# A change to a kernel

A Trainium2 kernel in raw Bass. Each change is traced through the code before it is run; then its result is given, and at the end why.

## The inputs

From the reference program:

~~~python
kernel_name = 'mk_conv_preact_d2_conv_nchw64_956b12'
_drawn_inputs = setup_inputs
def setup_inputs(seed: int = 0):
    np.random.seed(seed)
    _w = jnp.asarray
    def _rec_inputs():
        import jax
        import jax.numpy as jnp
        _gk = jax.random.key(seed)
        x = -7.109e-05 + 0.9999 * jax.random.normal(jax.random.fold_in(_gk, 1), (16, 64, 256, 256), jnp.float32)
        return x
    x = _rec_inputs()
    def _L0_conv_setup():
        import jax, jax.numpy as jnp
        import numpy as np
        N_HEADS = 4
        key = jax.random.key(seed)
        k1, k2, k3 = jax.random.split(key, 3)
        x = jax.random.normal(k1, (16, 64, 256, 256), dtype=jnp.float32)
        weight_re = jax.random.normal(k2, (4, 16, 16, 32, 17), dtype=jnp.float32) * 0.01
        weight_im = jax.random.normal(k3, (4, 16, 16, 32, 17), dtype=jnp.float32) * 0.01
        bias = jnp.zeros((64, 1, 1), dtype=jnp.float32)
        return {'x': x, 'weight_re': weight_re, 'weight_im': weight_im, 'bias': bias}
    _L0_conv_all = _L0_conv_setup()
    _L0_conv_in = {k: v for k, v in _L0_conv_all.items() if k in ('weight_re', 'weight_im', 'bias', )}
    del _L0_conv_all
    def _L1_conv_setup():
        import jax, jax.numpy as jnp
        import numpy as np
        B, C, H, W = (64, 64, 64, 64)
        EPS = 1e-05
        key = jax.random.key(seed)
        k1, k2 = jax.random.split(key)
        xs = 0.5 * jax.random.normal(k1, (B, C - 1, H, W), dtype=jnp.float32)
        x0 = jnp.sqrt(1.0 + jnp.sum(xs * xs, axis=1, keepdims=True))
        x = jnp.concatenate([x0, xs], axis=1)
        gamma = 0.5 + jax.random.uniform(k2, (C - 1,), dtype=jnp.float32)
        beta = 0.05 * jax.random.normal(jax.random.fold_in(key, 7), (C - 1,), dtype=jnp.float32)
        return {'x': x, 'gamma': gamma, 'beta': beta}
    _L1_conv_all = _L1_conv_setup()
    _L1_conv_in = {k: v for k, v in _L1_conv_all.items() if k in ('gamma', 'beta', )}
    del _L1_conv_all
    return {
        "x": x,
        "L0_conv_weight_re": _L0_conv_in["weight_re"],
        "L0_conv_weight_im": _L0_conv_in["weight_im"],
        "L0_conv_bias": _L0_conv_in["bias"],
        "L1_conv_gamma": _L1_conv_in["gamma"],
        "L1_conv_beta": _L1_conv_in["beta"],
    }
def setup_inputs(seed=0):
    import zlib
    import numpy as np
    out = dict(_drawn_inputs(seed))
    spreads = {'L0_conv_bias': (0.0, 0.1)}
    factors = {'L0_conv_weight_re': 6.432, 'L0_conv_weight_im': 6.292, 'L1_conv_beta': 2.694}
    for name, (base, spread) in spreads.items():
        noise = np.random.default_rng([zlib.crc32(name.encode()), seed]).standard_normal(out[name].shape)
        drawn = base * np.exp(spread * noise) if base else spread * noise
        out[name] = jnp.asarray(drawn.astype(out[name].dtype))
    for name, factor in factors.items():
        out[name] = (out[name] * factor).astype(out[name].dtype)
    return out
~~~

## The kernel

This version passes the check below. Parts that the changes do not touch are left out, as marked.

~~~python
import concourse.bass as bass
from concourse import mybir
from contextlib import ExitStack
FP32 = mybir.dt.float32
BF16 = mybir.dt.bfloat16
ALU = mybir.AluOpType
ACT = mybir.ActivationFunctionType
AX_X = mybir.AxisListType.X
C, H, W = 64, 256, 256
N = H * W
HALF = N // 2
HEADS, CI = 4, 16
# ... lines 13 to 18 left out
MAP_AT, MAP_STEP = 2, 4
MAP_ROWS = (((0, 0), (1, 0), (3, 0)), ((0, 1), (1, 1)), ((2, 0),))
def constants():
# ... lines 22 to 27 left out
    cols = np.arange(W).reshape(2, 128).T
# ... lines 29 to 66 left out
    for a, at in enumerate((12, 18)):
        for part, rows in enumerate(MAP_ROWS):
            for slot, again in rows:
                for s in range(2):
                    m[MAP_AT + MAP_STEP * (16 * a + 4 * slot + 2 * s + again), at + 2 * part + s] = 1.0
    c["misc"] = m
    return {k: np.ascontiguousarray(v, dtype=np.float32) for k, v in c.items()}
def is_at(b, n):
    return isinstance(b, int) and b == n
class Sync:
    def __init__(self, sp, met):
        self.sp, self.met, self.dma_start, self.Fori = sp, met, sp.dma_start, sp.Fori
    def wait_ge(self, sem, value):
        if not isinstance(value, int):
            value = self.sp.to_reg(value)
            self.sp.wait_ge(self.met, 16)
        self.sp.wait_ge(sem, value)
class Chain:
    def __init__(self, eng, sem):
        self.eng, self.sem, self.done, self.reg = eng, sem, 0, None
    def inc(self, ins):
        ins.then_inc(self.sem, 1)
        self.done += 1
# ... lines 90 to 103 left out
def stage_a(nc, ctx, io, B, keep):
    x, spec, stats, wmix, bias, cst = io["x"], io["spec"], io["stats"], io["wmix"], io["bias"], io["cst"]
    by_c = io["by_c"]
    sem = lambda n: ctx.enter_context(nc.semaphore("a_" + n))
    NX = 4
    Q = C // 8
    x_v = x.rearrange("b (h q i) (p j) w -> b q i p h (j w)", h=HEADS, i=2, p=128)
# ... lines 111 to 123 left out
    with ExitStack() as mem:
        sb = lambda n, s, d=FP32: mem.enter_context(nc.sbuf_tensor("a_" + n, s, d))
        ps = lambda n, s: mem.enter_context(nc.psum_tensor("a_" + n, s, FP32))
        xt = [keep["x"][:, TB * k:TB * k + TB].rearrange("p (h i w) -> p h i w", h=HEADS, i=2) for k in range(NX)]
# ... lines 128 to 139 left out
        sq = sb("sq", [128, Q, HEADS])
        sqk = sb("sqk", [128, Q, HEADS])
# ... lines 142 to 159 left out
        def _(sp):
# ... lines 161 to 163 left out
            def load(b, q):
                if not (isinstance(b, int) and 8 * b + q < NX):
                    sp.wait_ge(rows_mm, b * 16 + 2 * (q - NX) + 2)
                    sp.wait_ge(sq_done, b * 32 + 4 * (q - NX + 1))
                for i in range(2):
                    sp.dma_start(xt[q % NX][:, :, i], x_v[b, q, i]).then_inc(x_in[q % NX], 16)
            for q in range(2):
                load(0, q)
            for i, (t, name) in enumerate(consts[2:]):
                sp.dma_start(t[:], cst[name]).then_inc(const_in, 16)
            for h in range(HEADS):
                sp.dma_start(bias_t[KX * h:KX * h + KX], bias[CI * h:CI * h + CI].unsqueeze(0).to_broadcast((KX, CI))).then_inc(const_in, 16)
            for q in range(2, Q):
                load(0, q)
                if q == 3:
                    sp.dma_start(wm[:].rearrange("p o a n -> p (o a n)"), wmix).then_inc(w_in, 16)
            for q in range(Q):
                load(1, q)
            load_constants_b(sp, io, keep)
            with sp.Fori(2, B) as b:
                for q in range(Q):
                    load(b, q)
# ... lines 186 to 193 left out
        def _(pe):
# ... lines 195 to 271 left out
            with pe.Fori(2, B) as b:
# ... lines 273 to 284 left out
        def _(act):
# ... lines 286 to 332 left out
            with act.Fori(1, B) as b:
# ... lines 334 to 342 left out
        def _(dve):
# ... lines 344 to 352 left out
            def mix(q, waited=None):
                over = xh[:].rearrange("p k n -> p (k n)").unsqueeze(1).to_broadcast((128, 4, CI * M2))
# ... lines 355 to 358 left out
            def finish(b):
                bc = lambda k: mode_w[:, k].unsqueeze(1).to_broadcast((128, CI, M2))
# ... lines 361 to 369 left out
            def second_norm(b):
# ... lines 371 to 389 left out
                two = lambda a: a.unsqueeze(2).to_broadcast((128, 8, 2))
# ... lines 391 to 398 left out
            def first_norm(b):
                dve.wait_ge(sums_mm, b + 1)
                parts = t2[:].rearrange("p i m -> p (i m)")[:, 0:32].rearrange("p (q h) -> p q h", h=4)
                ch.inc(V.tensor_tensor(parts, p_sums[:, 0:32].rearrange("p (q h) -> p q h", h=4),
                                       misc[:, 0:4].unsqueeze(1).to_broadcast((128, 8, 4)), ALU.mult))
# ... lines 404 to 411 left out
            def start(b):
# ... lines 413 to 416 left out
                ch.inc(V.tensor_tensor(xh[:].rearrange("p k (g j) -> p g j k", j=4), xk[:].rearrange("p i m -> p (i m)").rearrange("p (g j k) -> p g j k", j=4, k=KY),
                                       row(22, 8).unsqueeze(2).unsqueeze(3).to_broadcast((128, 8, 4, KY)), ALU.mult))
# ... lines 419 to 421 left out
                ch.step(V.tensor_tensor(dcs, dcs, row(7, 8).unsqueeze(2).to_broadcast((128, 8, 2)), ALU.add))
# ... lines 423 to 447 left out
            with dve.Fori(2, B - 1) as b:
# ... lines 449 to 461 left out
        def _(pool):
            P = nc.gpsimd
            def first_rstd(b):
                pool.wait_ge(var1_ready, b + 1)
                P.tensor_tensor(sm[:, 22, 0:8], sm[:, 21, 0:8], sm[:, 24, 0:8], ALU.pow).then_inc(rstd1_ready, 1)
            def second_rstd(b):
                pool.wait_ge(var2_ready, b * 2 + 2)
                P.tensor_tensor(st[:, 0], st[:, 3], sm[:, 24], ALU.pow).then_inc(st_ready, 1)
                pool.wait_ge(st_ready, b * 2 + 1)
                P.tensor_tensor(st[:, 2], st[:, 3], st[:, 0], ALU.mult).then_inc(st_ready, 1)
# ... lines 472 to 484 left out
            P.memset(sm[:, 24], -0.5).then_inc(powers, 1)
            pool.wait_ge(powers, 1)
            first_rstd(0)
            with pool.Fori(1, B) as b:
# ... lines 489 to 502 left out
TB = 4096
TC = 2048
def tiles_b(x):
    return x.rearrange("b c h w -> b (c h w)").rearrange("b (p t n) -> b t p n", p=128, t=HALF // TB)
def load_constants_b(sp, io, keep):
    row = lambda a: a.unsqueeze(0).to_broadcast((128, C))
# ... lines 509 to 513 left out
def load_means_b(sp, nc, io, keep):
# ... lines 515 to 517 left out
    sp.dma_start(k["mrow"][:], macc.unsqueeze(0).to_broadcast((128, C))).then_inc(keep["mean_in"], 16)
    with nc.allow_non_contiguous_dma(reason="a hundred scalars, one to a partition"):
        for s in range(2):
            sp.dma_start(k["mcol"][s::2, :], macc.unsqueeze(1)).then_inc(keep["mean_in"], 16)
    for n, name in enumerate(("rcol", "mmcol")):
        for s in range(2):
            sp.dma_start(k[name][s::2, :], col[n]).then_inc(keep["mean_in"], 16)
def tiles_c(x):
    return x.rearrange("b c h w -> b (c h w)").rearrange("b (p t n) -> b t p n", p=128, t=HALF // TC)
def stage_b(nc, ctx, io, B, keep):
    x, spec, stats, bias, cst = io["x"], io["spec"], io["stats"], io["bias"], io["cst"]
    sem = lambda n: ctx.enter_context(nc.semaphore("b_" + n))
    NX, T = 4, HALF // TB
    HD = 128
    x_v = tiles_b(x)
    x0_v = x.rearrange("b c (q j r) w -> b c j q (r w)", j=4, r=2)
    dense_v = lambda a: a.rearrange("b s (k j n) -> b j (s k) n", j=4, n=512)
    maps_v = io["maps"].rearrange("b (q s) (k j n) -> b j (s k) q n", s=2, j=4, n=512)
    x_in, bc_in = keep["bx_in"], keep["bc_in"]
    setup, w_ready = sem("setup"), [sem(f"w_ready{k}") for k in range(2)]
    pow_done, mean_ready = sem("pow_done"), sem("mean_ready")
    al_mm, al_read, ls_read, x10_ready = sem("al_mm"), sem("al_read"), sem("ls_read"), sem("x10_ready")
    x0_in, sp_in = sem("x0_in"), sem("sp_in")
    v_ready, z_mm, z_sb, y_mm = sem("v_ready"), sem("z_mm"), sem("z_sb"), sem("y_mm")
    chain = sem("chain")
    squares_ready, roots, logs, dsum_ready = sem("squares_ready"), sem("roots"), sem("logs"), sem("dsum_ready")
    e_ready, maps_ready, maps_out, beta_out, dmap_out = sem("e_ready"), sem("maps_ready"), sem("maps_out"), sem("beta_out"), sem("dmap_out")
# ... lines 545 to 551 stand in the diff
        ps = lambda n, s: mem.enter_context(nc.psum_tensor("b_" + n, s, FP32))
        xt = [keep["x"][:, TB * k:TB * k + TB] for k in range(NX)]
        misc, ones, idft_h, idft_w, gb, brow, grow, btrow = (keep["b"][n] for n in ("misc", "ones", "idft_h", "idft_w", "gb", "brow", "grow", "btrow"))
        srow = keep["z0"][:].rearrange("p i c -> p (i c)")[:, 0:B * 3 * C].rearrange("p (b s c) -> p b s c", b=B, s=3)
        mrow, mcol, rcol, mmcol = (keep["b"][n] for n in ("mrow", "mcol", "rcol", "mmcol"))
        msr, gbrow, tmp = sb("msr", [128, C]), sb("gbrow", [128, C]), sb("tmp", [128, C])
        minus1 = sb("minus1", [128, 1])
        sc = sb("sc", [128, 16])
        arow, lrow = sb("arow", [128, B, C]), sb("lrow", [128, B, C])
        aw, awc = sb("aw", [128, B + 2, 2, 2]), sb("awc", [128, 2, 2, 47])
        ac, lc, q2, q3, dsum = sb("ac", [128, B]), sb("lc", [128, B]), sb("q2", [128, B]), sb("q3", [128, B]), sb("dsum", [128, B])
        ys_flat = keep["ys"][:].rearrange("p c m -> p (c m)")
        v1, v2 = (ys_flat[:, B * C * k:B * C * k + B * C].rearrange("p (b c) -> p b c", c=C) for k in range(2))
        vp = [sb(f"vp{k}", [128, B, C], BF16) for k in range(3)]
        uw = sb("uw", [64, B, C, 3])
        spt = sb("spt", [64, C, YS])
        prod = sb("prod", [64, C, M2])
        vm = sb("vm", [128, 3, M2])
        zs = sb("zs", [M2, 3, H])
        dn = sb("dn", [128, 8, 512])
        x0d, al, t1, t2, w1, w2, dist, beta = (dn[:, k] for k in range(8))
        dmap = sb("dmap", [128, 3, 512])
        coef, lmap, x10 = (dmap[:, k] for k in range(3))
        junk = sb("junk", [128, 512], BF16)
        maps = sb("maps", [128, 8, 512], BF16)
        p_al = [ps(f"p_al{k}", [128, 512]) for k in range(2)]
        p_ls = [ps(f"p_ls{k}", [128, 512]) for k in range(2)]
        p_y = [ps(f"p_y{k}", [128, 512]) for k in range(2)]
        p_z, p_zl = ps("p_z", [128, 512]), ps("p_zl", [128, 512])
        z0_banks = (p_z, p_zl, p_al[0], p_ls[0])
        block = mem.enter_context(nc.Block())
        @block.sync
        def _(sp):
            sp = Sync(sp, mean_in)
            row = lambda a, n: a.unsqueeze(0).to_broadcast((128, n))
            sp.dma_start(srow[:].rearrange("p b s c -> p (b s c)"), row(stats.rearrange("b s h i -> (b s h i)"), B * 3 * C)).then_inc(c2_in, 16)
            def load(b, t):
                if not (is_at(b, 0) and t < NX):
                    sp.wait_ge(al_mm, b * T + t - NX + 1)
# ... lines 591 to 603 stand in the diff
            sp.dma_start(keep["idft"][0:64].rearrange("p a b c -> p (a b c)"), cst["idft_c"]).then_inc(keep["pre_in"], 16)
# ... lines 605 to 610 stand in the diff
                pe.wait_ge(x_in[t % NX], b * (16 * T // NX) + (t // NX) * 16 + 16)
                if t == 0 and not (is_at(b, 0) or is_at(b, 1)):
                    pe.wait_ge(al_read, b - 1)
                    pe.wait_ge(ls_read, b - 1)
                for half in range(2):
                    k = 2 * t + half
                    for kind, out in enumerate((p_al[par], p_ls[par])):
                        for j in range(4):
                            at = 2048 * half + 512 * j
                            last = nc.tensor.matmul(out[32 * j:32 * j + 32, :], awc[:, par, kind, 15 - k:47 - k], xt[t % NX][:, at:at + 512],
                                                    start=(k == 0), stop=False, skip_group_check=True)
                last.then_inc(al_mm, 1)
            def layer_rows(b):
                pe.wait_ge(v_ready, b * 3 + 3)
                if not is_at(b, 0):
                    pe.wait_ge(z_sb, b * 2)
                for q in range(2):
                    nc.tensor.matmul(p_z[0:M2, 256 * q:256 * q + 256], vm[:, q], idft_h[:], start=True, stop=True)
                nc.tensor.matmul(p_zl[0:M2, 0:H], vm[:, 2], idft_h[:], start=True, stop=True).then_inc(z_mm, 1)
            def layer_cols(b, par):
                pe.wait_ge(z_sb, b * 2 + 2)
                if not (is_at(b, 0) or is_at(b, 1)):
                    pe.wait_ge(x10_ready, b - 1)
                for r in range(2):
                    nc.tensor.matmul(p_y[par][:, 256 * r:256 * r + 256], zs[:, 1, HD * r:HD * r + HD], idft_w[0:M2], start=True, stop=True)
                for q, out in ((0, p_al[par]), (2, p_ls[par])):
                    for r in range(2):
                        last = nc.tensor.matmul(out[:, 256 * r:256 * r + 256], zs[:, q, HD * r:HD * r + HD], idft_w[0:M2],
                                                start=False, stop=False, skip_group_check=True)
                last.then_inc(y_mm, 1)
            def entry(b, par):
                pe.wait_ge(w_ready[par], b + 2 - par)
                for t in range(T):
                    contract(b, t, par)
                    if t == T - 3:
                        layer_rows(b)
                    if t == T - 2:
                        layer_cols(b, par)
            def modes_part_0(part):
                if part > 3:
                    pe.wait_ge(z0_sb, part - 3)
                for c in range(8):
                    for at in range(2):
                        last = nc.tensor.matmul(z0_banks[part % 4][64 * at:64 * at + YS, 64 * c:64 * c + 64], keep["ys"][:, 8 * part + c], keep["idft"][:, 0, at], start=True, stop=True)
                last.then_inc(z0_mm, 1)
            pe.wait_ge(bc_in, BC_IN)
            pe.wait_ge(setup, 6)
            entry(0, 0)
            entry(1, 1)
            with pe.Fori(2, B - 1, 2) as b:
# ... lines 661 to 666 stand in the diff
            pe.wait_ge(al_read, B - 1)
            pe.wait_ge(ls_read, B - 1)
            for part in range(4):
                modes_part_0(part)
            pe.wait_ge(var_in, 1)
            pe.wait_ge(x10_ready, B - 1)
            nc.tensor.matmul(p_y[0][:, 0:1], ones[:], sc[:, 8:9], start=True, stop=True).then_inc(var_mm, 1)
            for part in range(4, 8):
                modes_part_0(part)
        @block.scalar
        def _(act):
            S = nc.scalar
            def copy_z(b):
                act.wait_ge(z_mm, b + 1)
                if not is_at(b, 0):
                    act.wait_ge(y_mm, b)
                S.activation(zs[:, 0:2].rearrange("m q h -> m (q h)"), p_z[0:M2, :], ACT.Copy).then_inc(z_sb, 1)
                S.activation(zs[:, 2], p_zl[0:M2, 0:H], ACT.Copy).then_inc(z_sb, 1)
            def distances(b):
                act.wait_ge(squares_ready, b * 2 + 1)
                S.activation(w1[:], t1[:], ACT.Sqrt, bias=minus1[:]).then_inc(roots, 1)
                act.wait_ge(squares_ready, b * 2 + 2)
                S.activation(w2[:], t2[:], ACT.Sqrt).then_inc(roots, 1)
                act.wait_ge(e_ready, b + 1)
                S.activation(dist[:], t1[:], ACT.Ln).then_inc(logs, 1)
                act.wait_ge(logs, b + 1)
                if not is_at(b, 0):
                    act.wait_ge(dsum_ready, b)
                S.activation(junk[:], dist[:], ACT.Square, accum_out=dsum[:, b:b + 1] if isinstance(b, int) else dsum[:, bass.ds(b, 1)]).then_inc(dsum_ready, 1)
            def entry(b):
                copy_z(b)
                distances(b)
            act.wait_ge(setup, 6)
            entry(0)
            with act.Fori(1, B) as b:
                entry(b)
            for part in range(8):
                act.wait_ge(z0_mm, part + 1)
                S.activation(keep["z0"][:, :, 16 * part:16 * part + 16].rearrange("m i (c s) -> m i c s", s=2),
                             z0_banks[part % 4][:].rearrange("m (c i s) -> m i c s", c=8, s=2), ACT.Copy).then_inc(z0_sb, 1)
        @block.gpsimd
        def _(pool):
            P = nc.gpsimd
            def load_modes(b):
                if not is_at(b, 0):
                    pool.wait_ge(v_ready, b * 3)
                for k in range(2):
                    pool.dma_start(spt[KX * k:KX * k + KX].rearrange("k (h i) m -> k h (i m)", h=HEADS),
                                   spec[b, k].rearrange("(h k) n -> k h n", h=HEADS)).then_inc(sp_in, 16)
            def store_urows(b):
                pool.wait_ge(v_ready, b * 3 + 3)
                with nc.allow_non_contiguous_dma(reason="three words of each channel"):
                    pool.dma_start(spec[b].rearrange("r (h k) (i m) -> r h k i m", k=KX, m=YS)[:, :, 0, :, M2:YS],
                                   uw[0::32, b].rearrange("r (h i) t -> r h i t", h=HEADS)).then_inc(uw_out, 16)
            def load_dense(b):
                if not is_at(b, 0):
                    pool.wait_ge(x10_ready, b)
                for j in range(4):
                    pool.dma_start(x0d[32 * j:32 * j + 32], x0_v[b, 0, j]).then_inc(x0_in, 16)
            def store_dense(b):
                pool.wait_ge(maps_ready, b + 1)
                for j in range(4):
                    at = slice(32 * j, 32 * j + 32)
                    pool.dma_start(maps_v[b, j], maps[at]).then_inc(maps_out, 16)
                    pool.dma_start(dense_v(io["bmap"])[b, j], beta[at]).then_inc(beta_out, 16)
                pool.dma_start(io["dmap"][b], dmap[:].rearrange("p m n -> p (m n)")).then_inc(dmap_out, 16)
            def entry(b, last=False):
                if not last:
                    load_modes(b + 1)
                store_urows(b)
                load_dense(b)
                store_dense(b - 1)
            P.memset(sc[:, 12:13], -0.5).then_inc(setup, 1)
            P.memset(sc[:, 13:14], 0.5).then_inc(setup, 1)
            P.memset(minus1[:], -1.0).then_inc(setup, 1)
            load_modes(0)
            pool.wait_ge(setup, 6)
            pool.wait_ge(mean_ready, 1)
            P.tensor_tensor(sc[:, 3:4], sc[:, 2:3], sc[:, 12:13], ALU.pow).then_inc(pow_done, 1)
            pool.wait_ge(aw_ready, 4)
            for b in range(2):
                P.tensor_copy(awc[:, b, :, 15:47:16], aw[:, b]).then_inc(w_ready[b], 2)
            load_modes(1)
            load_dense(0)
            pool.wait_ge(uw_ready, 1)
            store_urows(0)
            entry(1)
# ... lines 754 to 762 stand in the diff
            pool.wait_ge(dmap_out, B * 16)
        @block.vector
        def _(dve):
            V = nc.vector
            ch = Chain(dve, chain)
            s1 = lambda k: sc[:, k:k + 1]
            over_b = lambda a: a.unsqueeze(1).to_broadcast((128, B, C))
            def combine(b):
                dve.wait_ge(sp_in, b * 32 + 32)
                over_m = lambda a: a.unsqueeze(2).to_broadcast((64, C, M2))
                ch.step(V.tensor_tensor(prod[:], spt[:, :, 0:M2], over_m(arow[0:64, b]), ALU.mult))
                if not is_at(b, 0):
                    dve.wait_ge(z_mm, b)
                V.tensor_reduce(vm[0:64, 0], prod[:].rearrange("p c m -> p m c"), AX_X, ALU.add).then_inc(v_ready, 1)
                V.tensor_copy(vm[0:64, 1], spt[:, 0, 0:M2]).then_inc(v_ready, 1)
                dve.wait_ge(v_ready, b * 3 + 2)
                ch.step(V.tensor_tensor(prod[:], spt[:, :, 0:M2], over_m(lrow[0:64, b]), ALU.mult))
                V.tensor_reduce(vm[0:64, 2], prod[:].rearrange("p c m -> p m c"), AX_X, ALU.add).then_inc(v_ready, 1)
                dve.wait_ge(v_ready, b * 3 + 3)
            def col(a, b):
                return a[:, b:b + 1] if isinstance(b, int) else a[:, bass.ds(b, 1)]
            def dense(b, par):
                dve.wait_ge(x0_in, b * 64 + 64)
                dve.wait_ge(y_mm, b + 1)
                dve.wait_ge(al_mm, b * T + T)
# ... lines 788 to 847 left out
            dve.wait_ge(mean_in, MEAN_IN)
# ... lines 849 to 860 left out
            for s in range(2):
                mask = misc[:, 8 + s:9 + s].to_broadcast((128, B))
                V.scalar_tensor_tensor(out=aw[:, 0:B, 0, s], in0=rcol[:], scalar=mcol[:], in1=mask, op0=ALU.mult, op1=ALU.mult).then_inc(aw_ready, 1)
                V.scalar_tensor_tensor(out=aw[:, 0:B, 1, s], in0=keep["cols"][:, :, 0], scalar=gb[:, 1:2], in1=mask, op0=ALU.mult, op1=ALU.mult).then_inc(aw_ready, 1)
            ch.inc(V.memset(uw[:], 0.0))
# ... lines 866 to 871 left out
            ch.inc(V.tensor_scalar(keep["k"][:, 3:4], s1(6), 1.0, None, ALU.add))
            ch.step(V.tensor_tensor(tmp[:], gbrow[:], msr[:], ALU.mult))
            ch.step(V.tensor_copy(msr[:, 0:1], mrow[:, 0:1]))
            ch.inc(V.tensor_reduce(s1(7), tmp[:], AX_X, ALU.add))
            ch.inc(V.tensor_tensor(arow[:], srow[:, :, 0], over_b(msr[:]), ALU.mult))
            ch.inc(V.tensor_tensor(lrow[:], srow[:, :, 0], over_b(gbrow[:]), ALU.mult))
            ch.step(V.tensor_tensor(v1[:], over_b(brow[:]), srow[:, :, 1], ALU.subtract))
            ch.inc(V.tensor_scalar(q2[:], srow[:, :, 0, 0], s1(5), None, ALU.mult))
            ch.step(V.tensor_tensor(v2[:], v1[:], arow[:], ALU.mult))
            ch.step(V.tensor_reduce(ac[:], v2[:], AX_X, ALU.add))
            ch.inc(V.scalar_tensor_tensor(out=q3[:], in0=srow[:, :, 1, 0], scalar=-1.0, in1=q2[:], op0=ALU.mult, op1=ALU.mult))
            ch.step(V.tensor_tensor(v2[:], v1[:], lrow[:], ALU.mult))
            ch.step(V.tensor_reduce(lc[:], v2[:], AX_X, ALU.add))
            combine(0)
            ch.step(V.tensor_tensor(v2[:], srow[:, :, 2], over_b(mrow[:]), ALU.mult))
            ch.inc(V.tensor_copy(uw[0:1, :, :, 2], v1[0:1]))
            ch.inc(V.tensor_scalar(uw[0:1, :, :, 0], v2[0:1], -1.0, None, ALU.mult))
            ch.inc(V.tensor_copy(uw[32:33, :, :, 0], v2[32:33]))
            ch.step(V.tensor_scalar(uw[32:33, :, :, 1], v2[32:33], -1.0, None, ALU.mult))
            ch.inc(V.memset(s1(14), 0.0))
            V.memset(s1(15), 0.0).then_inc(uw_ready, 1)
            split(v2, v1)
            place(18, False)
            ch.step(V.tensor_tensor(v2[:], srow[:, :, 0], over_b(grow[:]), ALU.mult))
# ... lines 896 to 903 stand in the diff
            with dve.Fori(2, B - 1, 2) as b:
                ch.loop(b, 2, PER_B)
                combine(b)
                dense(b - 1, 1)
                weights(b + 1, 1)
                combine(b + 1)
                dense(b, 0)
                weights(b + 2, 0)
                ch.end(B - 2, 2)
            dense(B - 1, 1)
            dve.wait_ge(dsum_ready, B)
            V.tensor_reduce(s1(8), dsum[:], AX_X, ALU.add).then_inc(var_in, 1)
            dve.wait_ge(var_mm, 1)
            V.tensor_scalar(s1(9), p_y[0][:, 0:1], 1.0 / (B * N), None, ALU.mult).then_inc(var_ready, 1)
            dve.wait_ge(std_ready, 1)
            ch.step(V.tensor_scalar(keep["k"][:, 1:2], s1(10), EPS, None, ALU.add))
            ch.step(V.reciprocal(keep["k"][:, 0:1], keep["k"][:, 1:2]))
            ch.step(V.tensor_scalar(keep["k"][:, 2:3], keep["k"][:, 0:1], 2.0, None, ALU.mult))
PER_B = 16
def load_modes_0(sp, keep, spec, half):
    for k in range(2):
        sp.dma_start(keep["ys"][KX * k:KX * k + KX, 32 * half:32 * half + 32].rearrange("k (h i) m -> k h (i m)", h=2),
                     spec[0, k].rearrange("(h k) n -> k h n", h=HEADS)[:, 2 * half:2 * half + 2]).then_inc(keep["ys_in"][half], 16)
def stage_c(nc, ctx, io, B, keep):
    x, spec, cst, out = io["x"], io["spec"], io["cst"], io["out"]
    sem = lambda n: ctx.enter_context(nc.semaphore("c_" + n))
    T = HALF // TC
    CH = T // 2
    GR = 2 * T
    NB = 4
    x_v, o_v = tiles_c(x), tiles_c(out)
    o0_v = out.rearrange("b c (q j r) w -> b c j q (r w)", j=4, r=2)
    maps_v = io["maps"].rearrange("b r (t n) -> b t r n", n=TC)
    bmap_v = io["bmap"].rearrange("b s (t n h r) -> b t h s n r", t=T, n=2, h=2)
    x_in = keep["cx_in"]
# ... lines 939 to 945 stand in the diff
    u_done, f_done, sq_done, pp_done, o_done = sem("u_done"), sem("f_done"), sem("sq_done"), sem("pp_done"), sem("o_done")
    dn_in, t_read, chain = sem("dn_in"), sem("t_read"), sem("chain")
    arg_ready, th_ready, o0_ready, o0_out = sem("arg_ready"), sem("th_ready"), sem("o0_ready"), sem("o0_out")
    with ExitStack() as mem:
        sb = lambda n, s, d=FP32: mem.enter_context(nc.sbuf_tensor("c_" + n, s, d))
        ps = lambda n, s: mem.enter_context(nc.psum_tensor("c_" + n, s, FP32))
        xt = [keep["x"][:, TC * k:TC * k + TC] for k in range(NB)]
        ot = [keep["x"][:, TC * (NB + k):TC * (NB + k) + TC] for k in range(NB)]
        rt = [sb(f"rt{k}", [128, TC], BF16) for k in range(NB)]
        mv = keep["mv"]
        zc = [keep["z0"], sb("zc1", [128, 32, 2 * C])]
        ys = keep["ys"]
        pp = [sb(f"pp{k}", [128, 1024]) for k in range(2)]
        sq = [sb(f"sq{k}", [128, TC]) for k in range(2)]
        dmap = sb("dmap", [128, 3, 512])
        arg, th, o0 = (sb(n, [128, 512]) for n in ("arg", "th", "o0"))
        idft, misc = keep["idft"], keep["b"]["misc"]
        hw = sb("hw", [128, 47])
        p_u, p_f, p_p = ps("p_u", [128, 1024]), ps("p_f", [128, 1024]), ps("p_p", [128, 1024])
        p_z, p_t = ps("p_z", [128, 512]), ps("p_t", [128, 512])
        kc, kinv, k2, sb2 = (keep["k"][:, n:n + 1] for n in range(4))
        block = mem.enter_context(nc.Block())
        @block.sync
        def _(sp):
            def load_x(b, t):
                if not (is_at(b, 0) and t < NB):
                    sp.wait_ge(f_done, b * GR + 2 * (t - NB) + 2)
                    sp.wait_ge(sq_done, b * GR + 2 * (t - NB) + 2)
                sp.dma_start(xt[t % NB][:], x_v[b, t % T] if t < T else x_v[b + 1, t - T]).then_inc(x_in[t % NB], 16)
            def load_maps(b, t):
                if not (is_at(b, 0) and t < NB):
                    sp.wait_ge(f_mm, b * GR + 2 * (t - NB) + 2)
# ... lines 978 to 986 stand in the diff
                sp.wait_ge(o_done, b * GR + 2 * t + 2)
                sp.dma_start(o_v[b, t], ot[t % NB][:]).then_inc(o_out[t % NB], 16)
            def load_modes(b, half):
                for k in range(2):
                    sp.dma_start(ys[KX * k:KX * k + KX, 32 * half:32 * half + 32].rearrange("k (h i) m -> k h (i m)", h=2),
                                 spec[b, k].rearrange("(h k) n -> k h n", h=HEADS)[:, 2 * half:2 * half + 2]).then_inc(ys_in[half], 16)
            def load_dense(b):
                if not is_at(b, 0):
                    sp.wait_ge(o0_ready, b)
                sp.dma_start(dmap[:].rearrange("p m n -> p (m n)"), io["dmap"][b]).then_inc(dn_in, 16)
            def store_channel_0(b):
                sp.wait_ge(o0_ready, b + 1)
                for k in range(NB):
                    sp.wait_ge(o_out[k], b * 64 + 64)
                for j in range(4):
                    sp.dma_start(o0_v[b, 0, j], o0[32 * j:32 * j + 32]).then_inc(o0_out, 16)
            def entry(b, last=False):
                for t in range(T):
                    if not (last and t + 2 >= T):
                        load_maps(b, t + 2)
                        if not (is_at(b, 0) and t + 2 < NB):
                            load_x(b, t + 2)
                    if not (is_at(b, 0) and t < 2):
                        store(b, t - 2)
                    if t == 5 and not is_at(b, 0):
                        store_channel_0(b - 1)
                    if t == 7:
                        load_dense(b)
                    if not last:
                        if t in (5, 9):
                            half = (t - 5) // 4
# ... lines 1018 to 1024 stand in the diff
                entry(b, last=b == B - 1)
            for t in range(2):
                store(B, t - 2)
            store_channel_0(B - 1)
            sp.wait_ge(o0_out, B * 64)
        @block.tensor
        def _(pe):
            def modes_part(chunk, part):
                for c in range(8):
                    for at in range(2):
                        last = nc.tensor.matmul(p_z[64 * at:64 * at + YS, 64 * c:64 * c + 64], ys[:, 8 * part + c], idft[:, chunk, at], start=True, stop=True)
                last.then_inc(z_mm, 1)
            def first_layer(b, t, n):
                g = b * GR + 2 * t + n
                if n == 0:
                    pe.wait_ge(r_in[t % NB], b * (48 * T // NB) + 48 * (t // NB) + 48)
                    if is_at(b, 0) and t < 2:
                        pe.wait_ge(scaled_a, t + 1)
                    elif is_at(b, 0) and t == 4:
                        pe.wait_ge(scaled_b, 1)
                    elif t % CH == 0:
                        pe.wait_ge(z_sb, b * 16 + 8 * (t // CH))
                if not (is_at(b, 0) and t == 0 and n == 0):
                    pe.wait_ge(u_done, g)
                for r in range(2):
                    for at in range(2):
                        i = 4 * (t % CH) + 2 * n + r
                        last = nc.tensor.matmul(p_u[:, 512 * at + W * r:512 * at + W * r + W], zc[t // CH][64 * at:64 * at + 64, i],
                                                mv[t % NB][64 * at:64 * at + 64, W * (2 * n + r):W * (2 * n + r) + W], start=True, stop=True)
                last.then_inc(u_mm, 1)
            def factors(b, t, n):
# ... lines 1056 to 1059 left out
                for k in range(2):
                    for at, p in ((0, p_f), (64, p_p)):
                        c = 1024 * n + 512 * k
                        last = nc.tensor.matmul(p[:, 512 * k:512 * k + 512], keep["lw"][at:at + 64, b].rearrange("p c s -> p (c s)"), rt[t % NB][at:at + 64, c:c + 512], start=True, stop=True)
                last.then_inc(f_mm, 1)
            def sums(b, t):
                if t < 0:
                    b, t = b - 1, t + T
                pe.wait_ge(sq_done, b * GR + 2 * t + 2)
                if t == 0:
                    if is_at(b, 0):
                        pe.wait_ge(filled, 2)
                    else:
                        pe.wait_ge(t_read, b)
                for j in range(4):
                    last = nc.tensor.matmul(p_t[32 * j:32 * j + 32, :], hw[:, 15 - t:47 - t], sq[t % 2][:, 512 * j:512 * j + 512],
                                            start=(t == 0), stop=(t == T - 1), skip_group_check=True)
                last.then_inc(t_mm, 1)
            def entry(b, last=False):
                for t in range(T):
# ... lines 1080 to 1095 left out
            pe.wait_ge(filled, 1)
            for b in range(B):
                entry(b, last=b == B - 1)
            sums(B - 1, T - 1)
        @block.scalar
        def _(act):
# ... lines 1102 to 1112 left out
            def square(b, t, n):
                g = b * GR + 2 * t + n
                act.wait_ge(u_done, g + 1)
                if n == 0 and not (is_at(b, 0) and t < 2):
                    act.wait_ge(t_mm, b * T + t - 1)
                S.activation(sq[t % 2][:, 1024 * n:1024 * n + 1024], xt[t % NB][:, 1024 * n:1024 * n + 1024], ACT.Square, scale=keep["cols"][:, b, 0:1]).then_inc(sq_done, 1)
# ... lines 1119 to 1123 left out
            def entry(b, last=False):
                for t in range(T):
# ... lines 1126 to 1133 left out
            act.wait_ge(filled, 1)
# ... lines 1135 to 1139 left out
        def _(dve):
            V = nc.vector
            ch = Chain(dve, chain)
            def add_x(b, t, n):
                g = b * GR + 2 * t + n
                if n == 0:
                    dve.wait_ge(x_in[t % NB], b * (16 * T // NB) + 16 * (t // NB) + 16)
                dve.wait_ge(u_mm, g + 1)
                u = xt[t % NB][:, 1024 * n:1024 * n + 1024]
                V.scalar_tensor_tensor(out=u, in0=u, scalar=kc, in1=p_u[:], op0=ALU.mult, op1=ALU.add).then_inc(u_done, 1)
            def scale(b, t, n):
                g = b * GR + 2 * t + n
                at = slice(1024 * n, 1024 * n + 1024)
                if n == 0 and not (is_at(b, 0) and t < NB):
                    dve.wait_ge(o_out[t % NB], b * (16 * T // NB) + 16 * (t // NB))
                dve.wait_ge(f_mm, g + 1)
                dve.wait_ge(u_done, g + 1)
                V.scalar_tensor_tensor(out=ot[t % NB][:, at], in0=p_f[:], scalar=kinv, in1=xt[t % NB][:, at], op0=ALU.add, op1=ALU.mult).then_inc(f_done, 1)
            def channel_0(b):
                dve.wait_ge(dn_in, b * 16 + 16)
                dve.wait_ge(t_mm, b * T + T)
                if not is_at(b, 0):
                    dve.wait_ge(th_ready, b)
                V.tensor_tensor(arg[:], p_t[:], dmap[:, 0], ALU.mult).then_inc(t_read, 1)
                dve.wait_ge(t_read, b + 1)
                ch.step(V.scalar_tensor_tensor(out=arg[:], in0=dmap[:, 1], scalar=k2, in1=arg[:], op0=ALU.mult, op1=ALU.add))
                ch.step(V.tensor_tensor(arg[:], arg[:], dmap[:, 0], ALU.mult))
                V.tensor_scalar(arg[:], arg[:], sb2, 1.0, ALU.add, ALU.max).then_inc(arg_ready, 1)
            def entry(b):
                for t in range(T):
                    for n in range(2):
                        add_x(b, t, n)
# ... lines 1172 to 1183 stand in the diff
            for b in range(B):
                entry(b)
            channel_0(B - 1)
        @block.gpsimd
        def _(pool):
            P = nc.gpsimd
            def add(b, t, n):
                g = b * GR + 2 * t + n
                pool.wait_ge(f_done, g + 1)
                pool.wait_ge(pp_done, g + 1)
                o = ot[t % NB][:, 1024 * n:1024 * n + 1024]
                P.tensor_tensor(o, o, pp[n][:], ALU.add).then_inc(o_done, 1)
            def channel_0(b):
                pool.wait_ge(th_ready, b + 1)
                if not is_at(b, 0):
                    pool.wait_ge(o0_out, b * 64)
                P.tensor_tensor(o0[:], th[:], dmap[:, 2], ALU.add).then_inc(o0_ready, 1)
            def entry(b):
                for t in range(T):
                    for n in range(2):
# ... lines 1204 to 1211 stand in the diff
PRE_IN = 16 * 9
BC_IN = 16 * 8
def program(nc, args, B):
    io = dict(args)
    dram = lambda n, s, d=FP32: nc.dram_tensor(n, s, d, kind="Internal").ap()
    with ExitStack() as ctx:
        io["spec"] = dram("spec", (B, 2, HEADS * KX, CI * YS))
        io["stats"] = dram("stats", (B, 3, HEADS, CI))
        io["macc"] = dram("macc", (HEADS, CI))
        io["bmap"] = dram("bmap", (B, 2, HALF))
        io["maps"] = dram("maps", (B, 16, HALF), BF16)
        io["dmap"] = dram("dmap", (B, 128, 3 * 512))
        io["by_c"] = dram("by_c", (2, HEADS, CI, B))
        sems = lambda n, count: [ctx.enter_context(nc.semaphore(f"{n}{k}")) for k in range(count)]
        with ExitStack() as kept:
            sb = lambda n, s, d=FP32: kept.enter_context(nc.sbuf_tensor("keep_" + n, s, d))
            keep = {"x": sb("x", [128, 4 * TB]), "bx_in": sems("bx_in", 4), "cx_in": sems("cx_in", 4), "bc_in": ctx.enter_context(nc.semaphore("bc_in")),
                    "b": {"misc": sb("misc", [128, 24]), "gb": sb("gb", [128, 2]), "brow": sb("brow", [128, C]), "grow": sb("grow", [128, C]),
                          "btrow": sb("btrow", [128, C]), "idft_h": sb("idft_h", [128, H]), "idft_w": sb("idft_w", [YS, W]), "ones": sb("ones", [128, 128]),
                          "mrow": sb("mrow", [128, C]), "mcol": sb("mcol", [128, 1]), "rcol": sb("rcol", [128, B]), "mmcol": sb("mmcol", [128, B])},
                    "mean_in": ctx.enter_context(nc.semaphore("mean_in"))}
            stage_a(nc, ctx, io, B, keep)
            keep.update({"lw": sb("lw", [128, B, C, 2], BF16), "cols": sb("cols", [128, B, 2]),
                    "k": sb("k", [128, 4]), "ys": sb("ys", [128, C, YS]), "idft": sb("idft", [128, 2, 2, 64]),
                    "z0": sb("z0", [128, 32, 2 * C]), "mv": [sb(f"mv{k}", [128, 4 * W]) for k in range(4)],
                    "ys_in": [ctx.enter_context(nc.semaphore(f"ys_in{k}")) for k in range(2)],
                    "pre_in": ctx.enter_context(nc.semaphore("pre_in"))})
            stage_b(nc, ctx, io, B, keep)
            stage_c(nc, ctx, io, B, keep)
def arrays_of(x, w_re, w_im, bias, gamma, beta):
# ... lines 1242 to 1246 left out
    a = {"x": x, "wmix": wmix.reshape(HEADS * KX, -1), "bias": np.asarray(bias).reshape(C), "gamma": pad(gamma), "beta": pad(beta)}
# ... lines 1248 to 1251 left out
def build(nc, arrays):
# ... lines 1253 to 1255 left out
    B = arrays["x"].shape[0]
    io = {k: aps[k] for k in ("x", "wmix", "bias", "gamma", "beta", "gb")}
    io["cst"] = aps
    io["out"] = nc.dram_tensor("out", arrays["x"].shape, FP32, kind="ExternalOutput").ap()
# ... lines 1260 to 1268 left out
~~~

## The check

Each version is built for the chip and then run in the instruction-level simulator with its race detector on. The run must end, and the outputs must be finite and agree with the reference within bounds. A version can fail by a data race, a semaphore race, a deadlock, NaN or inf, wrong values, a read of memory that it has not written, or a refusal by the build. The simulator fills memory that was never written with NaN and refuses most reads of bytes that still belong to an earlier tile.

## Change 1, to the kernel above

~~~diff
--- before.py
+++ after.py
@@ -545,7 +545,7 @@
     var_in, var_mm, std_ready = sem("var_in"), sem("var_mm"), sem("std_ready")
     uw_ready, uw_out, aw_ready, var_ready = sem("uw_ready"), sem("uw_out"), sem("aw_ready"), sem("var_ready")
     MEAN_IN, C2_IN = 16 * 7, 16
-    mean_in, z0_sb, z0_mm = keep["mean_in"], sem("z0_sb"), sem("z0_mm")
+    mean_in, z0_sb, z0_mm, ys_zero = keep["mean_in"], sem("z0_sb"), sem("z0_mm"), sem("ys_zero")
     c2_in = sem("c2_in")
     with ExitStack() as mem:
         sb = lambda n, s, d=FP32: mem.enter_context(nc.sbuf_tensor("b_" + n, s, d))
@@ -591,13 +591,10 @@
                 sp.dma_start(xt[t % NX][:], x_v[b, t]).then_inc(x_in[t % NX], 16)
             for t in range(NX, T):
                 load(0, t)
-            with sp.Fori(1, B) as b:
+            for b in (1, 2):
                 for t in range(T):
                     load(b, t)
-            for t in range(4):
-                sp.wait_ge(al_mm, B * T - 3 + t // 2)
-                sp.dma_start(keep["x"][:, TC * t:TC * t + TC], tiles_c(x)[0, t]).then_inc(keep["cx_in"][t], 16)
-            sp.wait_ge(v_ready, 3 * B)
+            sp.wait_ge(ys_zero, 1)
             sp.wait_ge(uw_out, 16)
             for half in range(2):
                 load_modes_0(sp, keep, spec, half)
@@ -605,6 +602,12 @@
             for m in keep["mv"]:
                 for at in range(2):
                     sp.dma_start(m[64 * at:64 * at + 64], cst["idft_w"]).then_inc(keep["pre_in"], 16)
+            with sp.Fori(3, B) as b:
+                for t in range(T):
+                    load(b, t)
+            for t in range(4):
+                sp.wait_ge(al_mm, B * T - 3 + t // 2)
+                sp.dma_start(keep["x"][:, TC * t:TC * t + TC], tiles_c(x)[0, t]).then_inc(keep["cx_in"][t], 16)
         @block.tensor
         def _(pe):
             def contract(b, t, par):
@@ -661,6 +664,7 @@
                 entry(b, 0)
                 entry(b + 1, 1)
             pe.wait_ge(keep["pre_in"], PRE_IN)
+            pe.wait_ge(ys_zero, 1)
             for half in range(2):
                 pe.wait_ge(keep["ys_in"][half], 32)
             pe.wait_ge(z_sb, B * 2)
@@ -754,9 +758,9 @@
             with pool.Fori(2, B - 1) as b:
                 entry(b)
             entry(B - 1, last=True)
-            store_dense(B - 1)
             pool.wait_ge(var_ready, 1)
             P.tensor_tensor(sc[:, 10:11], sc[:, 9:10], sc[:, 13:14], ALU.pow).then_inc(std_ready, 1)
+            store_dense(B - 1)
             pool.wait_ge(uw_out, B * 16)
             pool.wait_ge(maps_out, B * 64)
             pool.wait_ge(beta_out, B * 64)
@@ -896,8 +900,8 @@
             split(v2, v1)
             place(12, True)
             combine(1)
-            ch.inc(V.memset(keep["ys"][64:128], 0.0))
             ch.inc(V.memset(keep["idft"][64:128], 0.0))
+            V.memset(keep["ys"][64:128], 0.0).then_inc(ys_zero, 1)
             dense(0, 0)
             dve.wait_ge(aw_ready, 4)
             weights(2, 0)
@@ -939,7 +943,7 @@
     o_out = [sem(f"o_out{k}") for k in range(NB)]
     r_in = [sem(f"r_in{k}") for k in range(NB)]
     ys_in, pre_in = keep["ys_in"], keep["pre_in"]
-    zeroed, filled = sem("zeroed"), sem("filled")
+    zeroed, filled = [sem(f"zeroed{k}") for k in range(NB)], sem("filled")
     scaled_a, scaled_b = sem("scaled_a"), sem("scaled_b")
     z_mm, z_sb = sem("z_mm"), sem("z_sb")
     u_mm, f_mm, t_mm = sem("u_mm"), sem("f_mm"), sem("t_mm")
@@ -978,9 +982,11 @@
                 if t >= T:
                     b, t = b + 1, t - T
                 r, m = rt[t % NB], mv[t % NB]
-                sp.dma_start(r[MAP_AT::MAP_STEP], maps_v[b, t].unsqueeze(1).to_broadcast((16, 2, TC))).then_inc(r_in[t % NB], 16)
                 for at in range(2):
                     sp.dma_start(m[64 * at + M2:64 * at + M2 + 2].rearrange("p (n r) -> p n r", n=2), bmap_v[b, t, at]).then_inc(r_in[t % NB], 16)
+                if is_at(b, 0) and t < NB:
+                    sp.wait_ge(zeroed[t], 1)
+                sp.dma_start(r[MAP_AT::MAP_STEP], maps_v[b, t].unsqueeze(1).to_broadcast((16, 2, TC))).then_inc(r_in[t % NB], 16)
             def store(b, t):
                 if t < 0:
                     b, t = b - 1, t + T
@@ -1018,7 +1024,6 @@
                             sp.wait_ge(z_mm, b * 16 + 4 + 4 * half)
                             load_modes(b + 1, half)
             sp.wait_ge(pre_in, PRE_IN)
-            sp.wait_ge(zeroed, NB)
             for t in range(2):
                 load_maps(0, t)
             for b in range(B):
@@ -1172,12 +1177,12 @@
                         scale(b, t, n)
                     if t == 0 and not is_at(b, 0):
                         channel_0(b - 1)
+            V.memset(rt[0][:], 0.0).then_inc(zeroed[0], 1)
             V.tensor_scalar(zc[0][:, 0:4], zc[0][:, 0:4], kc, None, ALU.mult).then_inc(scaled_a, 1)
             V.memset(p_z[:], 0.0).then_inc(filled, 1)
             V.tensor_scalar(zc[0][:, 4:16], zc[0][:, 4:16], kc, None, ALU.mult).then_inc(scaled_a, 1)
             V.memset(hw[:], 0.0).then_inc(chain, 1)
-            for r in rt[:2]:
-                V.memset(r[:], 0.0).then_inc(zeroed, 1)
+            V.memset(rt[2][:], 0.0).then_inc(zeroed[2], 1)
             dve.wait_ge(chain, 1)
             V.tensor_copy(hw[:, 15:47:16], misc[:, 8:10]).then_inc(filled, 1)
             ch.done = 1
@@ -1204,8 +1209,8 @@
                         add(b, t, n)
                     if t == 3 and not is_at(b, 0):
                         channel_0(b - 1)
-            for r in rt[2:]:
-                P.memset(r[:], 0.0).then_inc(zeroed, 1)
+            for k in (1, 3):
+                P.memset(rt[k][:], 0.0).then_inc(zeroed[k], 1)
             for b in range(B):
                 entry(b)
             channel_0(B - 1)
~~~

### Trace

1. Diff by hunk.
   - Stage b adds semaphore `ys_zero`.
   - Stage b SP runs b=1,2 unrolled, then waits `ys_zero` 1 and `uw_out` 16, then loads `ys`, `idft` and `mv`. `Fori(3, B)` and the `cx_in` loads follow. The wait `v_ready, 3 * B` is gone.
   - PE gains `pe.wait_ge(ys_zero, 1)`.
   - Pool moves `store_dense(B - 1)` behind the `std_ready` power.
   - DVE swaps two memsets; the `ys` one now increments `ys_zero` instead of `chain`.
   - Stage c makes `zeroed` four semaphores, moves the map load behind the bias loads and a wait on `zeroed[t]`, drops the common wait, and deals the `rt` memsets as 0, 2 to DVE and 1, 3 to Pool.

2. Sizes: T = 32768/4096 = 8 in stage b, 16 in stage c, NX = NB = 4, B = 16. No buffer grows. Four semaphores are added; stage a's count is left out, but the printed ones of stages b and c and the kept ones are well under a hundred, against the 256 per core that the Trainium skill's overview gives.

3. Does the unrolled SP prefix still feed x correctly? `load(1,0)` waits `al_mm` 8+0-4+1 = 5, so contract (0,4) has released slot 0. `load(2,7)` waits 16+7-3 = 20, so contract (2,3) is done. `Fori(3, B)` starts at `load(3,0)`: 24-3 = 21, contract (2,4), slot 0 again. The last, `load(15,7)`, waits 124, contract (15,3). Trips 1..15 are each made once, so `x_in` totals do not change. Integer waits skip the register path of `Sync`, as they should.

4. Can the new SP waits hang? `load(2,7)` needs PE in entry(2,0), which needs `w_ready[0]` at 4, hence `weights(2, 0)`. DVE issues that after the `ys` memset, so `ys_zero` is due by then and needs nothing from b=3 loads. `dense(0,0)` needs `al_mm` 8 and `y_mm` 1, from b=0. `uw_out` 16 comes from `store_urows(0)`, behind `load_modes(1)` (`v_ready` 3), `load_dense(0)` and `uw_ready`, all prologue work. No cycle on the printed lines.

5. What did `v_ready, 3 * B` protect? `load_modes_0` writes `ys` partitions 0..63, and `v1`, `v2` alias `ys_flat`. Does a DVE instruction still use them when `ys_zero` fires? The last printed use is `split(v2, v1)`, before `place(12, True)` and `combine(1)`. `combine(1)` contains `ch.step` calls and ends with `dve.wait_ge(v_ready, b * 3 + 3)`, that is 6. The earlier chained operations are therefore waited for before the memset is issued. The loop's `combine` touches `prod`, `spt`, `arow`, `lrow`, `vm`. The bodies of `split`, `place`, `dense` and `weights` are left out, but the printed calls pass the v tiles only to `split`, and the memset already overwrote half of those tiles at this place. DMA and memset take partitions 0..63 and 64..127, so they are disjoint.

6. Does `uw_out` 16 mean store 0 has landed? `store_urows(1)` increments the same semaphore once `v_ready` is 6, so it can be in flight. The Trainium skill's DMA page warns that two DMAs sharing a semaphore can fill each other's count. Is this newly exposed? With the old `v_ready` 48 wait, stores 1 to 14 could already be issued when SP checked for 16; that point admitted more foreign increments, not fewer. The new point comes earlier, after `al_mm` 20, when stores 0 and 1 and perhaps 2 may be issued. One path did order the old wait further: `v_ready` 48 implies that `load_modes(15)` landed on Pool's queue after store 0. If the queue orders those, it equally orders store 0 before store 1, since both are on that queue with `load_modes(2)` between them. So the removed wait gave no order that would not also cover the new place. A residual risk stays here, since the page grants no completion order to a queue.

7. PE reading `ys` and `idft` on 128 partitions: `ys_in` and `pre_in` cover rows 0..63, `ys_zero` covers the `ys` memset, and the `idft` memset precedes it on the DVE queue, is in the chain, and lies before `al_read` 15, which PE waits. `PRE_IN` = 144 = 16 × (1 + 8), matching one `idft_c` and eight `mv` loads. Early `ys_in` does not let PE start early: `z_sb` 32, `al_read` and `ls_read` 15 still stand before `modes_part_0`, so banks `p_z`, `p_zl`, `p_al[0]`, `p_ls[0]` are free of b=14 and earlier readers.

8. Chain count: one `ch.inc` fewer lowers `ch.done` by one in Python and the semaphore by one in step. `ch.loop(b, 2, PER_B)` counts the body, which is unchanged; the `Chain` bodies are left out.

9. `cx_in` loads: for t=0,1 `al_mm` 125 means contract (15,4) finished with slot 0; t=2,3 wait 126, slot 1. Coming after the whole Fori and behind these waits, they cannot overtake a load of the same slot. This closes.

10. Moved `store_dense(15)`: could `var_ready` wait on its DMAs? `dense(15,1)` needs at most map storage of b=14, issued in `entry(B - 1)`. `var_ready` then needs `dsum_ready`, `var_mm` and PE's first four parts, none from that store. Nothing printed afterwards on DVE writes `maps`, `beta` or `dmap`, and Pool still waits `maps_out`, `beta_out`, `dmap_out` in full. No hang, no overwrite.

11. Stage c: each `zeroed[k]` has one increment: DVE 0 and 2, Pool 1 and 3. `load_maps(0,0)` and `(0,1)` run before entry; t=2,3 inside `entry(0)` at t=0,1. Each waits its own memset before writing `r[2::4]`, so zero then map is ordered. At t=4 the slot is reused under `f_mm` 2 instead. For b=1 the test is false. The wrapped call t=16 has b raised first, so `is_at` sees 1.

12. Bias DMAs now go ahead of the zero wait. They write `mv`, not `rt`, after `pre_in` 144, and `bmap` was landed by stage b's `beta_out` wait. PE's first read waits `r_in` 48, which needs all three DMAs, and the third is issued after `zeroed[t]`; so `rt` is fully written before `factors`.

13. Could memsets be held up? DVE's sit before `entry(0)`; between them are scalings and the `p_z` and `hw` memsets, which print no wait. Pool's precede `add`. Both engines may write SBUF. The chain in stage c still gets one increment from `hw`, matching `ch.done = 1`.

14. Forecast: the riskiest new access is the early `load_modes_0` write over `v1`/`v2`, closed by `ys_zero` on a memset issued after `combine(1)`'s waits. The `uw_out` wait keeps a small doubt. No fault was found, so a pass is expected.

Verdict before the run: it passes the check (chance of passing: 84 in 100).

### Result

The version failed with a semaphore race.

~~~text
SemaphoreRace: SP (I-2482) waits for semaphore $179 b_uw_out >= 16, which can be met by Pool (I-3454) (incremented it to 16) and also by Pool (I-3454) (incremented it to 16), Pool (I-3512) (incremented it to 48): on hardware the wait may pass after either.
~~~

## Trying a fix

Step 6 found the exposure: SP (I-2482) waits `b_uw_out >= 16`, but store 1, on the same semaphore, may supply part of what I-3454 owes. Its argument that dropping `v_ready, 3 * B` loses no order fails. Store 0 needs its own semaphore, with Pool's final total reduced accordingly.

~~~diff
--- before.py
+++ after.py
@@ -545,4 +545,5 @@
     var_in, var_mm, std_ready = sem("var_in"), sem("var_mm"), sem("std_ready")
     uw_ready, uw_out, aw_ready, var_ready = sem("uw_ready"), sem("uw_out"), sem("aw_ready"), sem("var_ready")
+    uw_out_0 = sem("uw_out_0")
     MEAN_IN, C2_IN = 16 * 7, 16
     mean_in, z0_sb, z0_mm, ys_zero = keep["mean_in"], sem("z0_sb"), sem("z0_mm"), sem("ys_zero")
@@ -596,5 +597,5 @@
                     load(b, t)
             sp.wait_ge(ys_zero, 1)
-            sp.wait_ge(uw_out, 16)
+            sp.wait_ge(uw_out_0, 16)
             for half in range(2):
                 load_modes_0(sp, keep, spec, half)
@@ -722,5 +723,5 @@
                 with nc.allow_non_contiguous_dma(reason="three words of each channel"):
                     pool.dma_start(spec[b].rearrange("r (h k) (i m) -> r h k i m", k=KX, m=YS)[:, :, 0, :, M2:YS],
-                                   uw[0::32, b].rearrange("r (h i) t -> r h i t", h=HEADS)).then_inc(uw_out, 16)
+                                   uw[0::32, b].rearrange("r (h i) t -> r h i t", h=HEADS)).then_inc(uw_out_0 if is_at(b, 0) else uw_out, 16)
             def load_dense(b):
                 if not is_at(b, 0):
@@ -762,5 +763,6 @@
             P.tensor_tensor(sc[:, 10:11], sc[:, 9:10], sc[:, 13:14], ALU.pow).then_inc(std_ready, 1)
             store_dense(B - 1)
-            pool.wait_ge(uw_out, B * 16)
+            pool.wait_ge(uw_out_0, 16)
+            pool.wait_ge(uw_out, (B - 1) * 16)
             pool.wait_ge(maps_out, B * 64)
             pool.wait_ge(beta_out, B * 64)
~~~

Only `store_urows(0)` now increments `uw_out_0`, so SP's count of 16 can come from that store alone, and the early position of the wait is kept. The other 15 stores total 240, which Pool awaits at the end together with store 0. One semaphore is added. The remaining risk is a second fault hidden by the first, perhaps in left-out helpers around the early write over `v1` and `v2`; that weighs modestly. Chance of passing: 86 in 100.

The patched version passed the check.

The passing run confirms the cause: `uw_out_0` has one contributor, store 0, so a count of 16 now means that this store has landed. It cures the fault, though it was not run on a chip. Nothing the change set out to do is given up: the early `load_modes_0` and the late `Fori(3, B)` stay. Pool's closing waits still cover all 16 stores. The run does not prove any hunk alone.

## Why change 1 failed

By the Trainium skill's DMA page, a partial count on a semaphore that several DMAs in flight share does not name the DMA that landed.

Before the change, `v_ready` 48 needed `combine(15)`, hence `sp_in` 512, all mode loads. The last follow store 0 on Pool's queue, and each engine's strongly ordered increment lands after its earlier writes.

A chip can be harmed: stores 0 and 1 can be in flight together at the new place, so `load_modes_0` could read stale `spec[0]` words (not run). The message names I-3512, which raises the count to 48 and so is store 2. By the same strong order, store 2 comes behind store 0 on a chip: it waits for `v_ready` 9, hence for `combine(2)`, `sp_in` 96 and `load_modes(2)`. The increments that can stand in for those of store 0 there are store 1's.

The trace in hindsight. Step 6 concluded that "the removed wait gave no order that would not also cover the new place", which is false. Its ground, that the queue "equally orders store 0 before store 1", does not make a partial count unambiguous: 16 can mix the engines of two stores. `sp_in` 512 is the complete sum over all mode loads.

Tracing the new place would have shown the gap. `al_mm` 20 and `ys_zero` need `load_modes(1)` and `load_dense(0)`, both issued before `store_urows(0)`. `combine(2)`, which needs `load_modes(2)`, is required by PE at `layer_rows(2)`, after contract (2,5). So, on the printed lines (the bodies of `dense` and `weights` are partly left out), nothing that completed behind store 0 is implied.

Step 6's remark that the old point "admitted more foreign increments" overlooks that the threshold was already passed there. Step 5 asked what the removed wait protected, but looked only at `ys`. Step 14 carried the "small doubt" into a pass, although step 6 cites the very warning.

To carry over. When a wait ahead of a DMA-semaphore wait is removed or moved earlier, check whether later DMAs on the same semaphore can increment it there while the first is still in flight; if so, a partial threshold such as 16 no longer identifies the first DMA. A later increment does no harm where it is ordered after the wait, or after the increments that the wait counts.
